# A change to a kernel

A Trainium2 kernel in raw Bass for eight cores. Each change is traced through the code before it is run; then its result is given, and at the end why.

## The inputs

From the reference program:

~~~python
kernel_name = 'mk_sandwich_d1_jaxref_2048_ee11a4'
def setup_inputs(seed: int = 0):
    np.random.seed(seed)
    _w = jnp.asarray
    def _L0_attn_setup():
        import jax, jax.numpy as jnp
        import numpy as np
        B, T, C = (4, 4096, 2048)
        def _scan_op(a, bb):
            g_i, v_i = a
            g_j, v_j = bb
            return (g_j * g_i, g_j * v_i + v_j)
        key = jax.random.key(seed)
        k1, k2 = jax.random.split(key)
        x = jax.random.normal(k1, (B, T, C), dtype=jnp.float32)
        W = jax.random.normal(k2, (2 * C, C), dtype=jnp.float32) * (1.0 / np.sqrt(C))
        b = jnp.zeros((2 * C,), dtype=jnp.float32)
        return {'x': x, 'W': W, 'b': b}
    _L0_attn_in = _L0_attn_setup()
    def _L0_ffn_setup():
        import jax, jax.numpy as jnp
        import numpy as np
        B, S, D, H = (8, 4096, 2048, 5120)
        def ternarize_weight(w):
            abs_mean = jnp.maximum(jnp.mean(jnp.abs(w)), 1e-05)
            thr = 0.7 * abs_mean
            one = jnp.ones((), dtype=w.dtype)
            q = jnp.where(w > thr, one, jnp.where(w < -thr, -one, jnp.zeros((), dtype=w.dtype)))
            return w + jax.lax.stop_gradient(q * abs_mean - w)
        key = jax.random.key(seed)
        k1, k2, k3 = jax.random.split(key, 3)
        x = jax.random.normal(k1, (B, S, D), dtype=jnp.float32)
        w_fc = jax.random.normal(k2, (H, D), dtype=jnp.float32) / np.sqrt(D).astype(np.float32)
        w_proj = jax.random.normal(k3, (D, H), dtype=jnp.float32) / np.sqrt(H).astype(np.float32)
        return {'x': x, 'w_fc': w_fc, 'w_proj': w_proj}
    _L0_ffn_in = _L0_ffn_setup()
    _d = {
        "L0_attn_x": _L0_attn_in["x"],
        "L0_attn_W": _L0_attn_in["W"],
        "L0_attn_b": _L0_attn_in["b"],
        "L0_ffn_w_fc": _L0_ffn_in["w_fc"],
        "L0_ffn_w_proj": _L0_ffn_in["w_proj"],
    }
    _x0 = _d["L0_attn_x"]
    _d["L0_attn_x"] = jax.random.normal(jax.random.fold_in(jax.random.key(seed), 1), (16, 2048, 2048), dtype=_x0.dtype)
    del _x0
    return _d
~~~

## The kernel

This version passes the check below. Parts that the changes do not touch are left out, as marked.

~~~python
import contextlib
import numpy as np
import concourse.bass as bass
import concourse.mybir as mybir
from concourse.bass_utils import run_bass_kernel_spmd
F32 = mybir.dt.float32
BF16 = mybir.dt.bfloat16
FP8 = mybir.dt.float8e4
AF = mybir.ActivationFunctionType
ALU = mybir.AluOpType
AX = mybir.AxisListType
T, C, D, H = 4096, 2048, 4096, 5120
SEQ = 2048
EPS = 1e-5
P = 128
KC = C // P
NP = C // P
CHA = 256
NA = T // CHA
TA = CHA // P
CHF = 512
NF = T // CHF
TF = CHF // P
HT = H // P
NCB = C // 512
HG = 2
NW = 5
# ... lines 28 to 34 stand in the diff
    def __init__(self, sem):
        self.sem, self.n, self.todo, self.seen = sem, 0, [], {}
# ... lines 37 to 42 stand in the diff
                continue
            self.seen[sem.name] = v
            self.todo.append(lambda e, sem=sem, v=v: e.wait_ge(sem, v))
    def do(self, f, *marks):
        self.wait(*marks)
        self.n += 1
        sem = self.sem
        self.todo.append(lambda e: f(e).then_inc(sem, 1))
        return (sem, self.n)
    def quiet(self, f, *marks):
        self.wait(*marks)
        self.todo.append(f)
    def dma(self, slot, f, *marks):
        self.wait(*marks)
        slot.n += 16
        sem, n = slot.sem, slot.n
        self.todo.append(lambda e: f(e).then_inc(sem, 16))
        return (sem, n)
# ... lines 61 to 63 left out
class Slot:
    def __init__(self, sem):
        self.sem, self.n = sem, 0
class op:
    @staticmethod
    def activation(*a, **k):
        return lambda e: e.activation(*a, **k)
    @staticmethod
    def bn_aggr(*a, **k):
        return lambda e: e.bn_aggr(*a, **k)
    @staticmethod
    def bn_stats(*a, **k):
        return lambda e: e.bn_stats(*a, **k)
# ... lines 77 to 80 left out
    def dma_start(*a, **k):
        return lambda e: e.dma_start(*a, **k)
    @staticmethod
    def matmul(*a, **k):
        return lambda e: e.matmul(*a, **k)
    @staticmethod
    def memset(*a, **k):
        return lambda e: e.memset(*a, **k)
    @staticmethod
    def scalar_tensor_tensor(*a, **k):
        return lambda e: e.scalar_tensor_tensor(*a, **k)
# ... lines 92 to 98 left out
    def tensor_scalar(*a, **k):
        return lambda e: e.tensor_scalar(*a, **k)
    @staticmethod
    def tensor_tensor(*a, **k):
        return lambda e: e.tensor_tensor(*a, **k)
# ... lines 104 to 109 left out
def build_program():
    nc = bass.Bass("TRN2", target_bir_lowering=False)
    x_d = nc.dram_tensor("x", [T // P, P, C], F32, kind="ExternalInput").ap()
    w_d = nc.dram_tensor("W", [NP, 2, 2, P, 8 * P], F32, kind="ExternalInput").ap()
    bT_d = nc.dram_tensor("bT", [P, D // P], F32, kind="ExternalInput").ap()
    wfc_d = nc.dram_tensor("wfc", [HT, 2, P, 8 * P], F32, kind="ExternalInput").ap()
    wpj_d = nc.dram_tensor("wpj", [2, HH, 2, P, 2 * 512], F32, kind="ExternalInput").ap()
    id32_d = nc.dram_tensor("id32", [P, P], F32, kind="ExternalInput").ap()
# ... lines 118 to 123 stand in the diff
    sem = lambda n: est.enter_context(nc.semaphore(n))
    slots = lambda n, k: [Slot(sem(f"{n}{i}")) for i in range(k)]
    with est:
        PE, DVE, ACT, POOL, SP = (Line(sem("s_" + n)) for n in ("pe", "dve", "act", "pool", "sp"))
        def sb(stack, n, s, d):
# ... lines 129 to 170 stand in the diff
        bankB = [psB[:, i * 512:(i + 1) * 512] for i in range(4)]
        ra = contextlib.ExitStack()
# ... lines 173 to 184 stand in the diff
        wq = sb(rf, "wq", [P, HT, KC * P], QDT)
# ... lines 186 to 208 stand in the diff
        d_xr = slots("d_xr", 2)
        d_xb = slots("d_xb", 2)
        d_st = slots("d_st", 2)
        d_q7 = slots("d_q7", 2)
        d_q = slots("d_q", 3)
        d_wq = slots("d_wq", 10)
        d_wp = slots("d_wp", 7)
        d_hs = slots("d_hs", NST)
# ... lines 217 to 224 stand in the diff
        x1_mark = {}
        def next_bank():
            n = ring["at"] % ring["of"]
            ring["at"] += 1
            return ("AB"[n // 4], n % 4), (bankA + bankB)[n]
        xnT_mark = {k: [] for k in range(NA)}
        xnT_free = [None, None]
# ... lines 232 to 238 stand in the diff
            t = DVE.do(op.bn_aggr(sm["mv1"][:, :], st1[:, :]), t, free["nm1"])
# ... lines 240 to 246 stand in the diff
                op0=ALU.mult, op1=ALU.mult), t_rs, free["rs1"])
            t = ACT.do(op.activation(out=xn[:, :], in_=src[:, :], func=AF.Identity,
# ... lines 249 to 291 stand in the diff
        q_free = [None] * 3
        nslab = [0]
        def slab_load(src, n=3):
            i = nslab[0] % n
            nslab[0] += 1
            t = SP.dma(d_w[i], op.dma_start(out=stage[i], in_=src), slab_free[i])
            return i, t
        acc_free = [None]
        phase = [""]
        half = [False]
# ... lines 302 to 311 left out
        def tern_pass(srcs, thr, nthr, dst, marks, share):
            phase[0] = "tern"
            ahead = []
            def lower(n, i, t):
                k = n % 3
                if share:
                    t = ACT.do(op.activation(out=qst[k][:, :], in_=stage[i], func=AF.Sign, scale=1.0 - 2.0 ** -24,
                                             bias=thr, saturate=False), t, q_free[k])
# ... lines 320 to 323 left out
            for n in range(len(srcs)):
# ... lines 325 to 334 left out
                else:
# ... lines 336 to 338 left out
                    t = DVE.do(op.scalar_tensor_tensor(
                        out=qst[k][:, :], in0=stage[i], scalar=thr, in1=qst[k][:, :],
                        op0=ALU.is_gt, op1=ALU.add, saturate=False), t)
                slab_free[i] = done = t
                half[0] = True
                yield
                half[0] = False
                if ahead:
                    low = lower(n + 1, *ahead[0])
                yield
            store(len(srcs) - 1, done)
        def mean_abs(n, am, thr, nthr):
# ... lines 351 to 360 stand in the diff
            bank_free[key] = t
            t = DVE.do(op.tensor_scalar(out=amc[thr][:, :], in0=amc[am][:, :], scalar1=0.7,
                                        scalar2=None, op0=ALU.mult), t)
            t = DVE.do(op.tensor_scalar(out=amc[nthr][:, :], in0=amc[thr][:, :], scalar1=-1.0,
                                        scalar2=None, op0=ALU.mult), t)
            DVE.wait(t)
            ACT.wait(t)
        def prep_fc():
            fcs = [wfc_d[ht, k] for ht in range(HT) for k in range(2)]
            yield from abs_pass(fcs)
# ... lines 371 to 374 left out
        q7_done = []
        def prep_pj(start):
# ... lines 377 to 379 left out
            t = DVE.do(op.tensor_scalar(out=amc["amsq_pj"][:, :], in0=amc["am_pj"][:, :],
                                        scalar1=amc["am_pj"][:, :], scalar2=None, op0=ALU.mult))
            DVE.wait(t, start)
            ACT.wait(start)
# ... lines 384 to 387 left out
            def lower(n, i, t):
                return ACT.do(op.activation(out=q4_half(n), in_=stage[i], func=AF.Sign, scale=1.0 - 2.0 ** -24,
                                            bias=amc["thr_pj"][:, :], saturate=False), t, *q7_free[(n // 2) % 2])
# ... lines 391 to 397 left out
            for n in range(len(pjs)):
# ... lines 399 to 405 left out
                dst = q4_half(n)
# ... lines 407 to 434 left out
        def w_load():
            for n, (j, r, k) in enumerate(w_todo):
                w_prefetch(n, NW)
                i, t = w_ahead.pop(0)
                dst = wt[:, j, r, k * 1024:(k + 1) * 1024]
                if r == 0:
                    t = DVE.do(op.tensor_copy(out=dst, in_=stage[i]), t)
                else:
                    t = ACT.do(op.copy(out=dst, in_=stage[i]), t)
                slab_free[i] = t
                w_mark[j, r, k] = t
# ... lines 446 to 462 stand in the diff
                if k == 0:
                    PE.wait(w_mark[j, role, 0], w_mark[j, role, 1])
                for ct in range(KC):
                    f = op.matmul(
                        bank[:, role * CHA:(role + 1) * CHA], wt[:, j, role, ct * P:(ct + 1) * P],
                        xnT[k % 2][:, ct, :], start=(ct == 0), stop=(ct == KC - 1))
                    if role == 1 and ct == KC - 1:
                        t = PE.do(f)
                    else:
                        PE.quiet(f)
# ... lines 473 to 497 stand in the diff
            for j in pairs:
                i = hid(k, j)
                PE.wait(hT_mark[k, j], *(bank_free["B", b] for b in range(4)), t_const)
                t = PE.do(op.transpose(
                    psB[:, j * P:(j + 1) * P], hT(k, j, tt * P, (tt + 1) * P), id32[:, :]))
# ... lines 503 to 548 stand in the diff
        nhst, nz = [0], [0]
        z_free = [None] * NZ
        fc_read, wx_mark = {}, {}
        st_end = [None]
        def wq_load(g):
            wq_mark[g] = SP.dma(
                d_wq[g], op.dma_start(out=wq[:, 4 * g:4 * g + 4, :], in_=qfc_d[4 * g:4 * g + 4].rearrange("a p c -> p a c")),
# ... lines 556 to 573 left out
        def fc(q, ht):
            key, bank = next_bank()
            PE.wait(bank_free[key], wq_mark[ht // 4], *xn1T_mark[q])
# ... lines 577 to 591 left out
            t = ACT.do(op.activation(out=hst_of(q, i)[:, :, ht % HG, :],
                                     in_=zb[z][:, :].rearrange("p (a b) -> p a b", a=TF),
                                     func=AF.Square), t, *hst_free[i])
            z_free[z] = t
            if ht % HG == HG - 1:
                h_store(q, i, ht - 1, t)
        K2, T2 = KC // 2, CHF // 2
        def wq_of(g, r, c):
            return wq[:, g + HH * (r - 1), (c - 1) * K2 * P:c * K2 * P]
# ... lines 601 to 607 stand in the diff
            DVE.do(op.tensor_tensor(out=wq_of(g, 1, 2), in0=wq_of(g, 1, 2), in1=wq_of(g, 2, 2), op=ALU.subtract,
                                    saturate=False), wx_mark[g], fc_read[g + HH])
            wx_mark[g] = DVE.do(op.tensor_tensor(out=wq_of(g, 2, 1), in0=wq_of(g, 1, 1), in1=wq_of(g, 2, 1),
                                                 op=ALU.subtract, saturate=False))
# ... lines 612 to 618 stand in the diff
        t_mark = {}
        def t_make(q):
            x, o = xn1T[q % 2], xn1T[(q + 1) % 2]
            at["t"] = {3: b_of(o, 1, 1), 1: b_of(o, 1, 2), 7: b_of(o, 2, 1), 4: b_of(o, 2, 2), 6: tx[:, :, :],
                       5: b_of(x, 2, 2), 2: b_of(x, 1, 1)}
            DVE.wait(fc_read[HT - 1], st_end[0], *xn1T_mark[q])
            for m, a, b, o in ((3, (1, 2), (2, 2), ALU.subtract), (1, (1, 1), (2, 2), ALU.add),
                               (7, (2, 1), (2, 2), ALU.add), (4, (2, 1), (1, 1), ALU.subtract),
                               (6, (1, 1), (1, 2), ALU.add)):
                t_mark[q, m] = DVE.do(op.tensor_tensor(out=at["t"][m], in0=b_of(x, *a), in1=b_of(x, *b), op=o))
        def seven(q, g):
# ... lines 630 to 636 left out
            def add(r, c, bank, t, o=ALU.add):
# ... lines 638 to 651 left out
            for m in (3, 1, 5, 7, 4, 2, 6):
                key, bank = next_bank()
                PE.wait(bank_free[key], t_mark.get((q, m)), wx_mark[g], wx_mark[g + 1])
# ... lines 655 to 665 left out
                if m == 1:
                    DVE.wait(put(1, 1, bank, t))
# ... lines 668 to 674 left out
                if m == 4:
                    DVE.wait(put(2, 1, bank, t))
# ... lines 677 to 685 left out
                yield
            st_end[0] = t
        NPR = T // P // 2
        w7_mark = {}
        W7_AT = {2: 0, 5: 1, 6: 2, 7: 3, 4: 4, 3: 5, 1: 6}
        pc_free = []
        a_at, a_mark = {}, {}
        s_free, s_mark, nsum = [[], []], {}, [0]
        y_free = [[], []]
# ... lines 695 to 701 stand in the diff
            a_at[p, r, c] = i
            a_mark[p, r, c] = SP.dma(d_pc[i], op.dma_start(
                out=pc[i][:, :, :], in_=h_d[t][:, (c - 1) * HH * P:c * HH * P].rearrange("p (a b) -> p a b", a=HH)),
                *marks, *h_mark[t // TF])
        def a_of(p, rc):
            return pc[a_at[p, rc // 10, rc % 10]]
        def a_sum(p, m, a, b, o):
# ... lines 709 to 714 left out
        def product(p, m, use):
            raw = {3: 11, 4: 22}.get(m)
            if raw:
                lhs = a_of(p, raw)
                PE.wait(a_mark[p, raw // 10, raw % 10])
            else:
                i, t = s_mark[p, m]
                lhs = hsum[i]
                PE.wait(t)
            PE.wait(w7_mark[m])
            for c in range(2):
# ... lines 726 to 732 stand in the diff
                        PE.quiet(f)
                bank_free[key] = use(c, bank, t)
            if not raw:
                s_free[i] = [t]
            return t
        y_mark = {}
        def y_at(r, h, c):
            return y[r - 1][:, ((h - 1) * 2 + c) * 512:((h - 1) * 2 + c + 1) * 512]
        def y_set(r, h, c, bank, t):
            y_mark[r, h, c] = ACT.do(op.copy(out=y_at(r, h, c), in_=bank), t, *y_free[r - 1])
            return y_mark[r, h, c]
        def y_add(r, h, c, bank, t, how="add", last=False):
# ... lines 745 to 755 left out
        def use1(c, bank, t):
            m = y_set(1, 1, c, bank, t)
            DVE.wait(m)
# ... lines 759 to 764 left out
        def use4(c, bank, t):
            m = y_set(2, 1, c, bank, t)
            DVE.wait(m)
# ... lines 768 to 773 left out
        def xb_load(t):
            for i in range(2):
                k = nxb[0] % 2
                nxb[0] += 1
                xb_mark[t, i] = SP.dma(d_xb[k], op.dma_start(out=xb[k][:, :], in_=x1_d[t][:, i * 1024:(i + 1) * 1024]),
                                       xb_free[k], x1_mark[t])
        def ln4(t, r, pieces):
            m = DVE.do(op.bn_aggr(sm["mv4"][:, :], st4[r - 1][:, :]), *(y_mark[r, h, c] for h in (1, 2) for c in (0, 1)),
                       free["bs4"])
            st4_free[r - 1] = m
            m = DVE.do(op.tensor_scalar(out=s1["ve4"][:, :], in0=sm["mv4"][:, 1:2],
# ... lines 785 to 791 stand in the diff
            mb = DVE.do(op.scalar_tensor_tensor(
                out=s1["bs4"][:, :], in0=sm["mv4"][:, 0:1], scalar=-1.0, in1=s1["sc4"][:, :],
                op0=ALU.mult, op1=ALU.mult), m, free["bs4"])
            w = 1024 // pieces
            for i in range(2):
                x = xb[i]
                for j in range(pieces):
                    c = slice(j * w, (j + 1) * w)
                    cy = slice(i * 1024 + j * w, i * 1024 + (j + 1) * w)
                    m = ACT.do(op.activation(out=x[:, c], in_=x[:, c], func=AF.Identity,
                                             bias=s1["bs4"][:, :]), mb, xb_mark[t, i])
# ... lines 803 to 839 left out
        def step(g, n=1):
            for _ in range(n):
                if g is None or next(g, "end") == "end":
                    return
# ... lines 844 to 846 left out
        PREP = prep_fc()
# ... lines 848 to 853 left out
        t_a = SP.dma(d_xin, op.dma_start(out=xin[:, :], in_=x_d[0]))
        t_b = SP.dma(d_xb[0], op.dma_start(out=xr[:, :], in_=x_d[1]))
        w_prefetch(0, 3)
        wl = w_load()
        free["xin"] = t_a = ln_norm(xin, ln_stats(xin, t_a))
        ln_transpose(0, t_a)
        slab_free[3] = slab_free[4] = t_b = ln_norm(xr, ln_stats(xr, t_b))
        step(wl, 1)
        ln_transpose(1, t_b)
# ... lines 863 to 939 stand in the diff
        def prep_two(rate):
            prep_steps(PREP2, rate)
            if half[0]:
# ... lines 943 to 1009 stand in the diff
        for s in d_st:
            SP.wait((s.sem, s.n))
            POOL.wait((s.sem, s.n))
        with nc.Block() as block:
            @block.sync
            def _(e):
                SP.play(e)
            @block.tensor
            def _(e):
                PE.play(e)
            @block.vector
            def _(e):
                DVE.play(e)
            @block.scalar
            def _(e):
                ACT.play(e)
            @block.gpsimd
            def _(e):
                POOL.play(e)
    return nc
def kernel(L0_attn_x, L0_attn_W, L0_attn_b, L0_ffn_w_fc, L0_ffn_w_proj):
# ... lines 1031 to 1036 left out
    bT = c(b.reshape(D // P, P).T)
# ... lines 1038 to 1042 left out
        in_maps.append(dict(x=xs, W=Wl, bT=bT, wfc=wfcl, wpj=wpjl, id32=id32))
# ... lines 1044 to 1046 left out
~~~

## The check

Each version is built for the chip and then run in the instruction-level simulator with its race detector on. The run must end, and the outputs must be finite and agree with the reference within bounds. A version can fail by a data race, a semaphore race, a deadlock, NaN or inf, wrong values, a read of memory that it has not written, or a refusal by the build. The simulator fills memory that was never written with NaN and refuses most reads of bytes that still belong to an earlier tile.

## Change 1, to the kernel above

~~~diff
--- before.py
+++ after.py
@@ -28,7 +28,7 @@
 NST = 4
 NPC = 5
 HH = HT // 2
-NS = 10
+NS = 14
 NZ = 7
 QDT = FP8
 class Line:
@@ -37,6 +37,9 @@
     def wait(self, *marks):
         for m in marks:
             if m is None:
+                continue
+            if isinstance(m, list):
+                self.wait(*m)
                 continue
             sem, v = m
             if self.seen.get(sem.name, 0) >= v:
@@ -118,6 +121,7 @@
     out_d = nc.dram_tensor("out", [T // P, P, C], F32, kind="ExternalOutput").ap()
     x1_d = nc.dram_tensor("x1_s", [T // P, P, C], F32).ap()
     qfc_d = nc.dram_tensor("qfc_s", [HT, P, KC * P], QDT).ap()
+    xh_d = nc.dram_tensor("xh_s", [T // P, P, C], BF16).ap()
     w7_d = nc.dram_tensor("w7_s", [7, P, 2, HH, 512], QDT).ap()
     h_d = nc.dram_tensor("h_s", [T // P, P, HT * P], BF16).ap()
     est = contextlib.ExitStack()
@@ -129,42 +133,45 @@
             return stack.enter_context(nc.sbuf_tensor(n, s, d))
         bT = sb(est, "bT_sb", [P, D // P], F32)
         id32 = sb(est, "id32_sb", [P, P], F32)
-        ones = sb(est, "ones", [P, P], F32)
         mhalf = sb(est, "mhalf", [P, 1], F32)
-        amc = {n: sb(est, n, [P, 1], F32) for n in
-               ("am_fc", "thr_fc", "nthr_fc", "am_pj", "thr_pj", "nthr_pj", "amsq_pj", "red")}
+        def columns(name, names, w):
+            t = sb(est, name, [P, w * len(names)], F32)
+            return {n: t[:, w * i:w * i + w] for i, n in enumerate(names)}
+        amc = columns("amc", ("am_fc", "thr_fc", "nthr_fc", "am_pj", "thr_pj", "nthr_pj", "amsq_pj", "red"), 1)
         acc = sb(est, "acc", [P, 80], F32)
         st1 = sb(est, "st1", [P, 24], F32)
         st2 = sb(est, "st2", [P, 24], F32)
-        st4 = [sb(est, f"st4_{i}", [P, 24], F32) for i in range(2)]
-        sm = {n: sb(est, n, [P, 2], F32) for n in ("mv1", "mv2", "mv4")}
-        s1 = {n: sb(est, n, [P, 1], F32) for n in
-              ("ve1", "rs1", "nm1", "ve2", "rs2", "nm2", "ve4", "rs4", "sc4", "bs4")}
+        st4 = [st1, st2]
+        sm = columns("sm", ("mv1", "mv2", "mv3", "mv4"), 2)
+        s1 = columns("s1", ("ve1", "rs1", "nm1", "ve2", "rs2", "nm2", "ve3", "rs3", "nm3", "ve4", "rs4", "sc4", "bs4"), 1)
         cm = contextlib.ExitStack()
         xin = sb(cm, "xin", [P, C], F32)
         xn = sb(cm, "xn", [P, C], BF16)
         slab = [sb(cm, f"slab{i}", [P, 1024], F32) for i in range(3)]
         xr = sb(cm, "xr", [P, C], F32)
         qst = [sb(cm, f"qst{i}", [P, 1024], QDT) for i in range(3)]
+        xn3 = sb(cm, "xn3", [P, C], BF16)
         cm.close()
         cp = contextlib.ExitStack()
         xb = [sb(cp, f"xb{i}", [P, C // 2], F32) for i in range(2)]
         y = [sb(cp, f"y{i}", [P, C], F32) for i in range(2)]
         hs1 = sb(cp, "hs1", [P, HH, P], BF16)
+        pc_b = [sb(cp, f"pc{i}", [P, HH, P], BF16) for i in range(3, NPC)]
         cp.close()
         cw = contextlib.ExitStack()
         sb(cw, "gap0", [P, 12 * 1024], FP8)
         xr2 = sb(cw, "xr2", [P, C], F32)
-        gt2 = sb(cw, "gt2", [P, CHA], F32)
-        vt2 = sb(cw, "vt2", [P, CHA], F32)
-        sb(cw, "gap1", [P, 10 * 1024], FP8)
-        hTx = sb(cw, "hTx", [P, 3, CHA], F32)
+        sb(cw, "gap1", [P, 12 * 1024], FP8)
+        NX = 4
+        hTx = sb(cw, "hTx", [P, NX, CHA], F32)
         cw.close()
         cf = contextlib.ExitStack()
-        sb(cf, "gap2", [P, 24 * 1024], FP8)
+        wx1 = sb(cf, "wx1", [P, 4, 3, 1024], QDT)
+        sb(cf, "gap2", [P, 12 * 1024], FP8)
         hst_b = [sb(cf, f"hst_b{i}", [P, TF, HG, P], BF16) for i in range(NST)]
+        wx2 = sb(cf, "wx2", [P, 1, 3, 1024], QDT)
         cf.close()
-        sb(est, "below", [P, 35 * 1024], FP8)
+        sb(est, "below", [P, 39 * 1024], FP8)
         psA = [est.enter_context(nc.psum_tensor(f"psA{i}", [P, 512], F32)) for i in range(4)]
         psB = est.enter_context(nc.psum_tensor("psB", [P, 2048], F32))
         bankA = [t[:, :] for t in psA]
@@ -173,12 +180,9 @@
         wt = sb(ra, "wt", [P, NP, 2, KC * P], BF16)
         xnT = [sb(ra, f"xnT{i}", [P, KC, CHA], BF16) for i in range(2)]
         gt = [sb(ra, f"gt{i}", [P, CHA], F32) for i in range(2)]
-        vt = [sb(ra, f"vt{i}", [P, CHA], F32) for i in range(2)]
-        NHT = 22
+        NHT = 21
         hTr = sb(ra, "hTr", [P, NHT, CHA], F32)
         ra.close()
-        gt.append(gt2)
-        vt.append(vt2)
         rf = contextlib.ExitStack()
         xn1T0 = sb(rf, "xn1T0", [P, KC, CHF], BF16)
         zb = [sb(rf, f"zb{i}", [P, CHF], F32) for i in range(NZ)]
@@ -186,23 +190,33 @@
         xn1T1 = sb(rf, "xn1T1", [P, KC, CHF], BF16)
         q4 = [sb(rf, f"q4_{i}", [P, 4, 512], QDT) for i in range(2)]
         q5 = [sb(rf, f"q5_{i}", [P, 5, 512], QDT) for i in range(2)]
-        sb(rf, "gap", [P, 1024], FP8)
         tx = sb(rf, "tx", [P, KC // 2, CHF // 2], BF16)
-        wx = sb(rf, "wx", [P, NS, 3, KC * P // 2], QDT)
+        wx0 = sb(rf, "wx0", [P, 9, 3, 1024], QDT)
         rf.close()
         xn1T = [xn1T0, xn1T1]
+        wx = [t[:, g] for t, n in ((wx0, 9), (wx1, 4), (wx2, 1)) for g in range(n)]
         rh = contextlib.ExitStack()
         sb(rh, "gap3", [P, 126 * 1024], FP8)
         hst_a = [sb(rh, f"hst_a{i}", [P, TF, HG, P], BF16) for i in range(NST)]
         rh.close()
         rp = contextlib.ExitStack()
-        pc = [sb(rp, f"pc{i}", [P, HH, P], BF16) for i in range(3)]
+        pc = [sb(rp, f"pc{i}", [P, HH, P], BF16) for i in range(3)] + pc_b
         hs0 = sb(rp, "hs0", [P, HH, P], BF16)
-        pc += [sb(rp, f"pc{i}", [P, HH, P], BF16) for i in range(3, NPC)]
-        w7 = {m: sb(rp, f"w7_{m}", [P, 2, HH, 512], QDT) for m in (1, 5, 7, 4, 2, 6, 3)}
+        w7 = {}
+        w7_half = lambda m, c: w7.__setitem__((m, c), sb(rp, f"w7_{m}{c}", [P, HH, 512], QDT))
+        w7_half(6, 1)
+        for m in (3, 4, 1, 2):
+            w7_half(m, 0)
+            w7_half(m, 1)
+        w7_half(6, 0)
+        sb(rp, "gap4", [P, 6 * 1024], FP8)
+        for m in (5, 7):
+            w7_half(m, 0)
+            w7_half(m, 1)
         rp.close()
         hsum = [hs0, hs1]
         d_c = slots("d_c", 1)[0]
+        d_xh = slots("d_xh", 1)[0]
         d_w = slots("d_slab", NW)
         d_xin = slots("d_xin", 1)[0]
         d_tr = slots("d_tr", 2)
@@ -217,8 +231,7 @@
         d_pc = slots("d_pc", NPC)
         SP.dma(d_c, op.dma_start(out=bT[:, :], in_=bT_d[:, :]))
         t_const = SP.dma(d_c, op.dma_start(out=id32[:, :], in_=id32_d[:, :]))
-        DVE.do(op.memset(ones[:, :], 1.0))
-        t_ones = DVE.do(op.memset(mhalf[:, :], -0.5))
+        t_half = DVE.do(op.memset(mhalf[:, :], -0.5))
         ring = {"at": 0, "of": 4}
         bank_free = {("A", i): None for i in range(4)} | {("B", i): None for i in range(4)}
         wt_read = {}
@@ -232,7 +245,7 @@
         xn1T_mark = {q: [] for q in range(NF)}
         xn1T_free = [None, None]
         free = {"xin": None, "xn": None, "nm1": None, "rs1": None, "rs2": None, "nm2": None,
-                "xr": None, "rs4": None, "sc4": None, "bs4": None}
+                "xn3": None, "nm3": None, "rs3": None, "xr": None, "rs4": None, "sc4": None, "bs4": None}
         def ln_stats(src, t_in):
             for j in range(4):
                 t = DVE.do(op.bn_stats(st1[:, 6 * j:6 * j + 6], src[:, 512 * j:512 * j + 512]), t_in)
@@ -240,7 +253,7 @@
             t = DVE.do(op.tensor_scalar(out=s1["ve1"][:, :], in0=sm["mv1"][:, 1:2], scalar1=EPS,
                                         scalar2=None, op0=ALU.add), t)
             return POOL.do(op.tensor_tensor(out=s1["rs1"][:, :], in0=s1["ve1"][:, :], in1=mhalf[:, :],
-                                            op=ALU.pow), t, t_ones, free["rs1"])
+                                            op=ALU.pow), t, t_half, free["rs1"])
         def ln_norm(src, t_rs):
             t = DVE.do(op.scalar_tensor_tensor(
                 out=s1["nm1"][:, :], in0=sm["mv1"][:, 0:1], scalar=-1.0, in1=s1["rs1"][:, :],
@@ -249,43 +262,35 @@
                                      bias=s1["nm1"][:, :], scale=s1["rs1"][:, :]), t, free["xn"])
             free["nm1"] = free["rs1"] = t
             return t
-        def row_of(n):
-            if n < T // P:
-                k, tt = divmod(n, TA)
-                return (x_d[n], None, xnT[k % 2][:, :, tt * P:(tt + 1) * P], d_tr[k % 2],
-                        lambda: xnT_free[k % 2], xnT_mark[k])
-            n -= T // P
-            q, tt = divmod(n, TF)
-            return (x1_d[n], n, xn1T[q % 2][:, :, tt * P:(tt + 1) * P], d_tr[q % 2],
-                    lambda: xn1T_free[q % 2], xn1T_mark[q])
         def ln_transpose(n, t):
-            _, _, dst, slot, dst_free, marks = row_of(n)
-            t = SP.dma(slot, op.dma_start(out=dst, in_=xn[:, :], transpose=True), t, dst_free())
+            k, tt = divmod(n, TA)
+            t = SP.dma(d_tr[k % 2], op.dma_start(out=xnT[k % 2][:, :, tt * P:(tt + 1) * P], in_=xn[:, :],
+                                                 transpose=True), t, xnT_free[k % 2])
             free["xn"] = t
-            marks.append(t)
+            xnT_mark[k].append(t)
         def ln_load(n):
-            src, row, _, _, _, _ = row_of(n)
-            return SP.dma(d_xin, op.dma_start(out=xin[:, :], in_=src), free["xin"],
-                          None if row is None else x1_mark[row])
-        hold, held = [False], []
+            return SP.dma(d_xin, op.dma_start(out=xin[:, :], in_=x_d[n]), free["xin"])
         def rows():
-            last = 2 * (T // P)
             t_in = ln_load(TA)
             yield
-            for n in range(TA, last):
+            for n in range(TA, T // P):
                 t = ln_stats(xin, t_in)
                 yield
                 t = ln_norm(xin, t)
                 free["xin"] = t
                 yield
-                if n + 1 < last:
+                if n + 1 < T // P:
                     t_in = ln_load(n + 1)
                 yield
-                if hold[0]:
-                    held.append((n, t))
-                else:
-                    ln_transpose(n, t)
+                ln_transpose(n, t)
                 yield
+        xh_mark = {}
+        def x3_load(q):
+            for tt in range(TF):
+                n = q * TF + tt
+                xn1T_mark[q].append(SP.dma(d_tr[q % 2], op.dma_start(
+                    out=xn1T[q % 2][:, :, tt * P:(tt + 1) * P], in_=xh_d[n], transpose=True),
+                    xh_mark[n], xn1T_free[q % 2]))
         qfc_mark = {}
         stage = [s[:, :] for s in slab] + [xr[:, 0:1024], xr[:, 1024:2048]]
         slab_free = [None] * NW
@@ -351,10 +356,12 @@
             t = DVE.do(op.tensor_reduce(out=amc["red"][:, :], in_=acc[:, 0:n], axis=AX.X, op=ALU.add),
                        (ACT.sem, ACT.n))
             acc_free[0] = t
+            ones = stage[0][:, 0:P]
+            t = DVE.do(op.memset(ones, 1.0), slab_free[0])
             yield
             key, bank = next_bank()
-            t = PE.do(op.matmul(bank[:, 0:1], ones[:, :], amc["red"][:, :], start=True, stop=True),
-                      t, t_ones, bank_free[key])
+            slab_free[0] = t = PE.do(op.matmul(bank[:, 0:1], ones, amc["red"][:, :], start=True, stop=True),
+                                     t, bank_free[key])
             yield
             t = DVE.do(op.tensor_scalar(out=amc[am][:, :], in0=bank[:, 0:1], scalar1=1.0 / (H * C),
                                         scalar2=EPS, op0=ALU.mult, op1=ALU.max), t)
@@ -446,17 +453,16 @@
                 if k == 1:
                     yield
         hT_mark = {}
-        NX = 3
         hT_free = [None] * (NHT + NX)
-        gv_free = [None, None, None]
-        gv_at, ngv = {}, [0]
+        gt_free = [None, None]
+        gt_at, ngt = {}, [0]
         def hid(k, j):
             n = k * NP + j
             return NHT + n if n < NX else (n - NX) % NHT
         def hT(k, j, a, b):
             i = hid(k, j)
             return hTr[:, i, a:b] if i < NHT else hTx[:, i - NHT, a:b]
-        def gemm1(k, j, third=False):
+        def gemm1(k, j):
             key, bank = next_bank()
             PE.wait(bank_free[key], *xnT_mark[k])
             for role in range(2):
@@ -473,25 +479,25 @@
             wt_read[j] = t
             if j == NP - 1:
                 xnT_free[k % 2] = t
-            n = 2 if third else ngv[0] % 2
-            ngv[0] += not third
-            gv_at[k, j] = n
-            t1 = ACT.do(op.activation(out=gt[n][:, :], in_=bank[:, 0:CHA], func=AF.Sigmoid,
-                                      bias=bT[:, j:j + 1]), t, t_const, gv_free[n])
-            t = ACT.do(op.activation(out=vt[n][:, :], in_=bank[:, CHA:2 * CHA], func=AF.Tanh,
-                                     bias=bT[:, NP + j:NP + j + 1]), t)
-            bank_free[key] = t
-            return t
-        def scan(k, j, t):
-            n, i = gv_at[k, j], hid(k, j)
+            return key, bank, t
+        def scan(k, j, key, bank, t):
+            n, i = ngt[0] % 2, hid(k, j)
+            ngt[0] += 1
             if k % (SEQ // CHA) == 0:
                 init, t0 = 0.0, None
             else:
                 init, t0 = hT(k - 1, j, CHA - 1, CHA), hT_mark[k - 1, j]
+            ACT.do(op.activation(out=gt[n][:, :], in_=bank[:, 0:CHA], func=AF.Sigmoid,
+                                 bias=bT[:, j:j + 1]), t, t_const, gt_free[n])
+            t = ACT.do(op.activation(out=hT(k, j, 0, CHA), in_=bank[:, CHA:2 * CHA], func=AF.Tanh,
+                                     bias=bT[:, NP + j:NP + j + 1]), hT_free[i])
+            bank_free[key] = t
+            return lambda: scan_do(k, j, n, init, t, t0)
+        def scan_do(k, j, n, init, t, t0):
             t = DVE.do(op.tensor_tensor_scan(
-                out=hT(k, j, 0, CHA), data0=gt[n][:, :], data1=vt[n][:, :], initial=init,
-                op0=ALU.mult, op1=ALU.add), t, t0, hT_free[i])
-            gv_free[n] = t
+                out=hT(k, j, 0, CHA), data0=gt[n][:, :], data1=hT(k, j, 0, CHA), initial=init,
+                op0=ALU.mult, op1=ALU.add), t, t0)
+            gt_free[n] = t
             hT_mark[k, j] = t
         t_trans = {}
         def trans(k, tt, pairs):
@@ -503,46 +509,63 @@
                 t_trans[k, tt] = t
                 if tt == TA - 1:
                     hT_free[i] = t
-        def ln2(k):
-            for tt in range(TA):
-                row = k * TA + tt
-                if tt == TA - 1:
-                    trans(k, tt, range(NP))
-                    yield
-                other = k == 0 and tt == 1
-                buf = xr2 if other else xr
+        class Back:
+            def __init__(self, k):
+                self.k, self.t, self.buf, self.t_x = k, {}, {}, {}
+            def x(self, tt):
+                row = self.k * TA + tt
+                other = self.k == 0 and tt == 1
+                self.buf[tt] = xr2 if other else xr
                 before = slab_free[0:2] if other else [free["xr"], slab_free[3], slab_free[4]]
-                t_x = POOL.dma(d_xr[other], op.dma_start(out=buf[:, :], in_=x_d[row]), *before)
-                yield
-                t = t_trans[k, tt]
+                self.t_x[tt] = POOL.dma(d_xr[other], op.dma_start(out=self.buf[tt][:, :], in_=x_d[row]), *before)
+            def s(self, tt):
                 for j in range(4):
-                    tb = DVE.do(op.bn_stats(st2[:, 6 * j:6 * j + 6], psB[:, 512 * j:512 * j + 512]), t)
+                    tb = DVE.do(op.bn_stats(st2[:, 6 * j:6 * j + 6], psB[:, 512 * j:512 * j + 512]),
+                                t_trans[self.k, tt])
                 t = DVE.do(op.bn_aggr(sm["mv2"][:, :], st2[:, :]), tb)
                 t = DVE.do(op.tensor_scalar(out=s1["ve2"][:, :], in0=sm["mv2"][:, 1:2], scalar1=EPS,
                                             scalar2=None, op0=ALU.add), t)
-                t = POOL.do(op.tensor_tensor(out=s1["rs2"][:, :], in0=s1["ve2"][:, :], in1=mhalf[:, :],
-                                             op=ALU.pow), t, t_ones, free["rs2"])
-                yield
-                tn = DVE.do(op.scalar_tensor_tensor(
+                self.t[tt] = POOL.do(op.tensor_tensor(out=s1["rs2"][:, :], in0=s1["ve2"][:, :], in1=mhalf[:, :],
+                                                      op=ALU.pow), t, t_half, free["rs2"])
+            def t_(self, tt):
+                buf = self.buf[tt]
+                self.tn = DVE.do(op.scalar_tensor_tensor(
                     out=s1["nm2"][:, :], in0=sm["mv2"][:, 0:1], scalar=-1.0, in1=s1["rs2"][:, :],
-                    op0=ALU.mult, op1=ALU.mult), t, free["nm2"])
+                    op0=ALU.mult, op1=ALU.mult), self.t[tt], free["nm2"])
                 t = DVE.do(op.scalar_tensor_tensor(
                     out=buf[:, :], in0=psB[:, :], scalar=s1["rs2"][:, :], in1=buf[:, :],
-                    op0=ALU.mult, op1=ALU.add), t_x)
+                    op0=ALU.mult, op1=ALU.add), self.t_x[tt])
                 for b in range(4):
                     bank_free["B", b] = t
-                free["rs2"] = t
-                yield
+                free["rs2"] = self.t[tt] = t
+            def b(self, tt):
+                row, buf = self.k * TA + tt, self.buf[tt]
                 t = ACT.do(op.activation(out=buf[:, :], in_=buf[:, :], func=AF.Identity,
-                                         bias=s1["nm2"][:, :]), t)
-                free["nm2"] = t
-                DVE.wait(tn)
-                x1_mark[row] = POOL.dma(d_st[other], op.dma_start(out=x1_d[row], in_=buf[:, :]), t)
-                if other:
-                    slab_free[0] = slab_free[1] = x1_mark[row]
+                                         bias=s1["nm2"][:, :]), self.t[tt])
+                free["nm2"] = self.t[tt] = t
+                DVE.wait(self.tn)
+                x1_mark[row] = POOL.dma(d_st[buf is xr2], op.dma_start(out=x1_d[row], in_=buf[:, :]), t)
+            def s3(self, tt):
+                for j in range(4):
+                    t = DVE.do(op.bn_stats(st2[:, 6 * j:6 * j + 6], self.buf[tt][:, 512 * j:512 * j + 512]), self.t[tt])
+                t = DVE.do(op.bn_aggr(sm["mv3"][:, :], st2[:, :]), t, free["nm3"])
+                t = DVE.do(op.tensor_scalar(out=s1["ve3"][:, :], in0=sm["mv3"][:, 1:2], scalar1=EPS,
+                                            scalar2=None, op0=ALU.add), t)
+                self.t[tt] = POOL.do(op.tensor_tensor(out=s1["rs3"][:, :], in0=s1["ve3"][:, :], in1=mhalf[:, :],
+                                                      op=ALU.pow), t, t_half, free["rs3"])
+            def n3(self, tt):
+                row, buf = self.k * TA + tt, self.buf[tt]
+                t = DVE.do(op.scalar_tensor_tensor(
+                    out=s1["nm3"][:, :], in0=sm["mv3"][:, 0:1], scalar=-1.0, in1=s1["rs3"][:, :],
+                    op0=ALU.mult, op1=ALU.mult), self.t[tt], free["rs3"])
+                t = ACT.do(op.activation(out=xn3[:, :], in_=buf[:, :], func=AF.Identity,
+                                         bias=s1["nm3"][:, :], scale=s1["rs3"][:, :]), t, free["xn3"])
+                free["nm3"] = free["rs3"] = t
+                free["xn3"] = xh_mark[row] = POOL.dma(d_xh, op.dma_start(out=xh_d[row], in_=xn3[:, :]), t)
+                if buf is xr2:
+                    slab_free[0] = slab_free[1] = [x1_mark[row], t]
                 else:
-                    free["xr"] = x1_mark[row]
-                yield
+                    free["xr"] = [x1_mark[row], t]
         wq_mark = {}
         hst_free = [[] for _ in range(NST)]
         h_mark = {q: [] for q in range(NF)}
@@ -601,7 +624,7 @@
         def wx_make(g, *marks):
             DVE.wait(wq_mark[g // 4], wq_mark[(g + HH) // 4], *marks)
             for n, (a, b) in enumerate((((1, 1), (2, 2)), ((1, 1), (1, 2)), ((2, 1), (2, 2)))):
-                t = DVE.do(op.tensor_tensor(out=wx[:, g, n, :], in0=wq_of(g, *a), in1=wq_of(g, *b), op=ALU.add,
+                t = DVE.do(op.tensor_tensor(out=wx[g][:, n, :], in0=wq_of(g, *a), in1=wq_of(g, *b), op=ALU.add,
                                             saturate=False))
             wx_mark[g] = t
         def wx_place(g):
@@ -612,7 +635,7 @@
         def w_operand(g, m, ct):
             c = slice(ct * P, (ct + 1) * P)
             if m in (1, 5, 2):
-                return wx[:, g, {1: 0, 5: 1, 2: 2}[m], c]
+                return wx[g][:, {1: 0, 5: 1, 2: 2}[m], c]
             return wq_of(g, *{3: (1, 1), 4: (2, 2), 7: (1, 2), 6: (2, 1)}[m])[:, c]
         def b_of(x, r, c):
             return x[:, (r - 1) * K2:r * K2, (c - 1) * T2:c * T2]
@@ -695,7 +718,9 @@
         xb_free, xb_mark, nxb = [None, None], {}, [0]
         st4_free = [None, None]
         def w7_load(m, *marks):
-            w7_mark[m] = SP.dma(d_wp[m - 1], op.dma_start(out=w7[m][:, :, :, :], in_=w7_d[W7_AT[m]]), *marks, *q7_done)
+            for c in range(2):
+                w7_mark[m] = SP.dma(d_wp[m - 1], op.dma_start(out=w7[m, c][:, :, :], in_=w7_d[W7_AT[m]][:, c]),
+                                    *marks, *q7_done)
         def a_load(p, r, c):
             i, marks = pc_free.pop(0)
             t = 2 * p + r - 1
@@ -726,7 +751,7 @@
                 key, bank = next_bank()
                 PE.wait(bank_free[key])
                 for ht in range(HH):
-                    f = op.matmul(bank, lhs[:, ht, :], w7[m][:, c, ht, :], start=(ht == 0), stop=(ht == HH - 1))
+                    f = op.matmul(bank, lhs[:, ht, :], w7[m, c][:, ht, :], start=(ht == 0), stop=(ht == HH - 1))
                     if ht == HH - 1:
                         t = PE.do(f)
                     else:
@@ -785,7 +810,7 @@
                                         scalar1=amc["amsq_pj"][:, :], scalar2=EPS,
                                         op0=ALU.mult, op1=ALU.add), m)
             m = POOL.do(op.tensor_tensor(out=s1["rs4"][:, :], in0=s1["ve4"][:, :], in1=mhalf[:, :],
-                                         op=ALU.pow), m, t_ones, free["rs4"])
+                                         op=ALU.pow), m, t_half, free["rs4"])
             m = DVE.do(op.tensor_scalar(out=s1["sc4"][:, :], in0=s1["rs4"][:, :],
                                         scalar1=amc["am_pj"][:, :], scalar2=None, op0=ALU.mult), m, free["sc4"])
             free["rs4"] = m
@@ -863,77 +888,81 @@
         step(wl, 1)
         ROWS = rows()
         step(ROWS)
-        back = None
-        def back_slot(k, j):
-            n = {0: 1, 3: 1, 4: 1, 5: 1, 7: 1, 8: 1, 10: 1, 11: 1}.get(j, 0)
-            if j < 3:
-                trans(k, 0, [13 + j])
-            step(back, n)
-        def back_late(j):
-            if j == 6:
-                step(back)
+        BACK = {0: "x0", 2: "s0", 3: "t0", 4: "b0", 5: "q0", 6: "n0", 7: "x1 s1", 10: "t1", 11: "b1", 12: "q1", 13: "n1"}
+        def back_do(back, parts):
+            for p in parts.split():
+                part = {"x": back.x, "s": back.s, "t": back.t_, "b": back.b, "q": back.s3, "n": back.n3}[p[0]]
+                part(int(p[1]))
+        def back_slot(back, j):
+            if j < 2:
+                trans(back.k, 0, [13 + j])
+            back_do(back, BACK.get(j, ""))
+        def back_late(back, j):
+            if j == 1:
+                trans(back.k, 0, [15])
+            if j == 5:
+                trans(back.k, 1, range(NP))
         AHEAD = 9
         for j in range(NP):
             step(ROWS, {0: 2, 1: 2, 2: 2, 3: 2, 12: 1, 13: 1, 14: 1}.get(j, 0))
             step(wl, 2)
             if j >= 13:
                 trans(0, 0, range(11) if j == 13 else [j - 3])
-            tv = gemm1(0, j)
-            scan(0, j, tv)
+            scan(0, j, *gemm1(0, j))()
             if j >= NP - AHEAD:
-                tv = gemm1(1, j - (NP - AHEAD))
-                scan(1, j - (NP - AHEAD), tv)
-        back = ln2(0)
+                scan(1, j - (NP - AHEAD), *gemm1(1, j - (NP - AHEAD)))()
+        back = Back(0)
         late = []
         for j in range(AHEAD, NP):
             n = j - AHEAD
             step(ROWS, {0: 2, 2: 2, 3: 1}.get(n, 0))
             if n == 0:
                 trans(0, 0, [13, 14, 15])
-            step(back, {0: 1, 1: 1, 2: 2, 3: 1, 4: 1, 5: 1, 6: 1}.get(n, 0))
+            back_do(back, {0: "x0 x1", 1: "s0", 2: "t0 b0", 3: "q0", 4: "s1 n0", 5: "t1", 6: "b1"}.get(n, ""))
+            late.append((j, gemm1(1, j)))
             if n == 2:
-                gv_free[2] = slab_free[2]
-            tv = gemm1(1, j, third=(n == 2))
-            late.append((j, tv))
-            if n == 2:
-                step(back)
+                trans(0, 1, range(NP))
+                free["xn3"] = t_trans[0, 1]
             if n >= 2:
-                for m, tv in late:
-                    scan(1, m, tv)
+                for m, g in late:
+                    scan(1, m, *g)()
                 late = []
-            if n == 2:
-                slab_free[2] = gv_free[2]
         q_free = [t_trans[0, 1]] * 3
-        back = ln2(1)
         for k in range(2, NA):
             last = k == NA - 1
             for j in range(NP):
-                if k == 2 and j < 3:
-                    if j == 2:
-                        trans(1, 0, range(NP))
-                    step(back, j == 0)
-                else:
-                    back_slot(k - 1, j)
+                if k == 2 and j == 0:
+                    first, back = back, Back(1)
+                    back_do(first, "q1")
+                    trans(1, 0, range(13))
+                if k == 2 and j == 1:
+                    back_do(first, "n1")
+                back_slot(back, j)
                 if j >= 13:
                     trans(k, 0, range(11) if j == 13 else [j - 3])
                 if last:
-                    if j == 2:
+                    if j == 4:
                         xn1T_free[0] = wt_read[1]
-                    step(ROWS, {2: 2, 3: 1, 4: 2, 6: 1, 7: 1, 8: 2, 10: 1, 11: 1, 12: 2}.get(j, 0))
-                elif j in (1, 2, 3, 4, 7, 8, 9, 10) or k == NA - 2 and j in (12, 13, 14):
+                        x3_load(0)
+                elif j in (0, 1, 2, 3, 8, 9, 10, 11):
                     step(ROWS)
+                twice = phase[0] == "tern" and j in (13, 15)
                 if phase[0] != "tern":
                     step(PREP)
-                elif j in (0, 2, 5, 6, 9, 11, 12, 13, 14, 15):
+                elif j in (1, 4, 6, 9, 11, 13, 14, 15):
                     step(PREP)
                 if last and j in (11, 13):
                     wq_load((j - 11) // 2)
-                tv = gemm1(k, j)
-                if half[0]:
-                    step(PREP)
-                back_late(j)
-                scan(k, j, tv)
-            back = ln2(k)
+                g = gemm1(k, j)
+                back_late(back, j)
+                do = scan(k, j, *g)
+                for _ in range(1 + twice):
+                    if half[0]:
+                        step(PREP)
+                    if _ < twice:
+                        step(PREP)
+                do()
+            back = Back(k)
         drain(PREP)
         xn1T_free[1] = wt_read[NP - 1]
         PREP2 = prep_pj(wt_read[NP - 1])
@@ -943,67 +972,66 @@
                 step(PREP2)
         for ht in range(HT):
             if ht < NP:
-                back_slot(NA - 1, ht)
+                back_slot(back, ht)
                 if ht == NP - 1:
-                    a_end = (PE.sem, PE.n), (DVE.sem, DVE.n), (ACT.sem, ACT.n)
-            if ht >= 2 and ht % 2 == 0 and ht <= 32:
-                step(ROWS)
+                    a_end = (PE.sem, PE.n), (DVE.sem, DVE.n), (ACT.sem, ACT.n), *q_free
+            if ht == 6:
+                x3_load(1)
             if ht % 4 == 1 and ht < 32:
                 wq_load(2 + ht // 4)
-            if ht >= 17 and ht % 2 == 1:
-                if ht < 37:
-                    wx_make((ht - 17) // 2, *a_end)
-            if ht >= HT - NS:
-                wx_place(ht - (HT - NS))
+            if 17 <= ht < 17 + NS:
+                wx_make(ht - 17, *a_end)
+            if ht >= 30:
+                wx_place(ht - 30)
             prep_two(0.9)
             fc(0, ht)
-            back_late(ht)
+            back_late(back, ht)
         q7_free[0] = q7_free[1] = [m for f in hst_free for m in f]
         hst_free = [[free["xr"]] + f for f in hst_free]
         ring["of"], ring["at"] = 8, 0
         plain = list(range(NS, HH)) + list(range(HH + NS, HT))
-        FIRST = 4
+        FIRST = 2
         for q in range(1, NF):
             last = q == NF - 1
             if last:
                 drain(PREP2)
             t_make(q)
+            if q == 1:
+                for g in range(HT - 30, NS):
+                    wx_place(g)
             for ht in plain[:FIRST]:
                 fc(q, ht)
-            hold[0] = True
             for g in range(0, NS, 2):
-                if g in (2, 4, 6, 8):
-                    step(ROWS, {2: 1, 4: 2, 6: 1, 8: 1}[g])
                 for n, _ in enumerate(seven(q, g)):
                     if not last and n < 6:
-                        prep_two(0.3 if phase[0] == "abs" else 0.24)
-            hold[0] = False
+                        prep_two(0.33 if phase[0] == "abs" else 0.27)
             xn1T_free[(q + 1) % 2] = st_end[0]
             if last:
                 pc_free += [(i, [st_end[0]]) for i in range(3)]
-                w7_load(3, st_end[0], *a_end)
                 for r, c in ((1, 1), (2, 2), (1, 2)):
                     a_load(0, r, c)
-                for m in (1, 7, 6):
-                    w7_load(m, st_end[0])
+                    if r == c == 1:
+                        w7_load(3, st_end[0])
+                for m in (1, 5, 7):
+                    w7_load(m, st_end[0], *a_end)
             for n, ht in enumerate(plain[FIRST:]):
                 if not last:
                     if n == 0:
-                        ln_transpose(*held.pop())
-                    step(ROWS, {2: 2, 3: 1, 5: 1, 6: 2, 7: 1, 9: 1, 10: 2, 11: 1}.get(n, 0))
-                    prep_two(1.3 if phase[0] == "abs" else 0.69)
-                elif n == 8:
-                    w7_load(5, fc_read[HH - 1])
+                        x3_load(q + 1)
+                    prep_two(1.4 if phase[0] == "abs" else 0.75)
+                elif n == 6:
+                    w7_load(4, fc_read[HH - 1])
                 fc(q, ht)
         m_end = fc_read[HT - 1]
-        w7_load(4, m_end)
+        z_end = (ACT.sem, ACT.n)
+        h_end = [m for f in hst_free for m in f]
         w7_load(2, m_end)
-        z_end = (ACT.sem, ACT.n)
-        pc_free += [(3, [z_end]), (4, [z_end])]
+        w7_load(6, m_end, z_end)
+        pc_free += [(3, [*h_end, st_end[0]]), (4, [*h_end, st_end[0]])]
         a_load(0, 2, 1)
-        s_free = [[z_end], [m for f in hst_free for m in f]]
-        xb_free = [free["xin"], free["xin"]]
-        y_free = [[free["xn"], *slab_free[:3]], [free["xn"], *slab_free[:3]]]
+        s_free = [[z_end], h_end]
+        xb_free = [st_end[0], st_end[0]]
+        y_free = [[st_end[0], *slab_free[:3]], [st_end[0], *slab_free[:3]]]
         a_sum(0, 1, 11, 22, ALU.add)
         for p in range(NPR):
             pair(p)
~~~

### Trace

1. Inventory, in diff order.
- NS goes 10→14, and `wait` accepts lists. DRAM `xh_s` is added.
- Small columns are packed and `ones` is dropped. `xn3` is added, `pc3/pc4` move to the low area, `vt/gt2/vt2` go, `hTx` has 4 slots, `wx` is split in three, "below" is 39 KiB.
- `NHT` is 21, `w7` is laid out by halves, `d_xh` is added.
- `row_of` and `hold` go. `rows` covers only x, and `x3_load` transposes `xh_d`.
- `mean_abs` builds ones in `stage[0]`.
- `gemm1/scan`: Tanh writes straight to hT.
- `ln2` becomes `Back` with parts x, s, t, b, q, n.
- `wx[g]`, the `w7_load` halves, the main schedule, `wx_place`, FIRST and the tail marks change.

2. Space. The cm stack is xin 8192 + xn 4096 + slabs 12288 + xr 8192 + qst 3072 + xn3 4096 = 39936 = 39·1024. cp is 8+16+5+10 = 39 KiB, cw 12+8+12+4 = 36, cf 12+12+8+3 = 35. ra is 128+16+2+21 = 167 KiB, rf 16+14+80+16+4+5+4+27 = 166, rp 15+5+10+80+10+6+40 = 166. The fixed part is 128+512+4+32+320+96+96+32+52 = 1272 B. The total is 206·1024+1272 = 212216 B, under the about 208 KiB (224−16 KiB) that the Trainium skill's SBUF page leaves. It fits.

3. Aliases in the low area, in KiB: xin 0-8, xn 8-12, slab0 12-16, slab1 16-20, slab2 20-24, xr 24-32, qst 32-35, xn3 35-39. xr2 is 12-20, which is slab0 and slab1. hTx is 32-36, wx1 0-12, hst_b 24-32, wx2 32-35.

4. Does Tanh overwrite a state column still needed? Slots repeat after 21. (1,9) is n=25 and takes slot 0 from (0,4), whose last column DVE scan (1,4) reads. ACT waits `hT_free[i]` for the PE reader only, but the Sigmoid ahead of it waits `gt_free[n]`, the scan two back, here (1,7), which is later than (1,4) on DVE. A middle case, (k+1,5) over (k,0), comes after `back_late` issues `trans(k, 1, ...)`. The order holds.

5. hTx slot 3 against xn3: `free["xn3"] = t_trans[0, 1]` covers PE. The DVE init reads precede the `nm3` instruction that ACT waits for. Closed.

6. Late scans at n=0,1,2 hold three of four A banks, and `bank_free[key]` is set in `scan` before a fourth is taken. `trans(0, 1, ...)` follows t0 at n=2. No bank clash.

7. wx: `wx_make(ht - 17)` runs g=0..13. g=13 at ht=30 needs wq groups 3 and 8, loaded by ht=25. `wx_place` does 0..9 at ht 30..39 and 10..13 after `t_make(1)`, each behind `fc_read[g+HH]`. wx2 over qst is covered by `*q_free` in `a_end`; wx1 over xn by the PE mark that waited for the transposes. These agree.

8. w7: (3) lies on wq rows 0-9 after st_end; (4) on rows 10-19 at n=6, after fc 19 (plain[2:] is 16,17,18,19,34,35,36,37,38,39); (1) on rows 20-29; (2) on rows 30-39 after m_end; (6) on xn1T1 and zb with m_end and z_end; (5) and (7) on q4/q5, tx and wx0 with a_end, st_end and q7_done. Only the second half's mark is kept, which is the full count. Sound.

9. Who protects xr2 until row 1 is finished? Before, `ln2` set `slab_free[0] = slab_free[1] = x1_mark[row]` in the same part as the store, reached at n=6 of the late loop, before k=2. Now `b` does not set it; only `n3` does: `slab_free[0] = slab_free[1] = [x1_mark[row], t]`. For Back(0), row 1:
- n=6 runs "b1";
- k=2, j=0 runs `back_do(first, "q1")`;
- k=2, j=1 runs `back_do(first, "n1")`.
Between the last two, at k=2, j=0, `if phase[0] != "tern": step(PREP)` runs with phase "". PREP is `prep_fc`, which starts with `abs_pass(fcs)`. Its body is left out, but its slabs come through `slab_load`, whose only guard is `slab_free[i]`.

10. Which slab does that first load take? `slab_load` uses `nslab[0] % n`. The weight loads number NP·2·2 = 64, so if they all go through this counter (the prefetch body is left out), the next index with n=3 is 64 % 3 = 1, slab1, the upper half of xr2. `slab_free[1]` then still holds the last `w_load` copy's mark, older than the POOL load of x row 1. A second load ahead would take slab2, and a third slab0.

11. Could something else order it? The SP load is issued at j=0. The ACT read `in_=buf[:, :]` of n3 is issued at j=1 and nothing makes SP wait for it; no SP wait at j=0 can name a later ACT instruction. The DVE bn_stats of q1 and the POOL store to `x1_d[row]` have no path to the slab load either: `x1_mark[1]` is not in slab_free yet. So an SP write to KiB 16-20 is unordered with reads of the same bytes by DVE and the store. That is a data race, and it can also damage row 1's values.

12. Remaining: `x3_load` issues four transposes on one `d_tr` slot with no wait for one another between them, and readers wait `*xn1T_mark[q]`, values +16, +32, +48, +64. The Trainium skill's DMA page warns that DMAs in flight sharing a semaphore can fill each other's counts; the last wait covers the data, but the first three may be ambiguous, a possible semaphore race. It would first arise at k=15, far later. All transposes stay on SP, so one stream.

13. `mean_abs`: ones in `stage[0]` waits slab_free[0] and frees it by the matmul mark. Fine. Nested lists are handled by the recursive `wait`.

14. Weighing. The slab reuse at k=2, j=0 comes first, and its bytes overlap whenever the first PREP step loads slab 0 or 1; the count gives slab 1. Only the unseen body of `abs_pass` or of the prefetch could avert it. The x3_load waits rank second. The forecast is a data race on xr2.

Verdict before the run: it fails with a data race (chance of passing: 19 in 100).

### Result

The version failed with a data race.

~~~text
RaceCondition: Single-core race (core 0)
WRITE(slab1) without proper synchronization with prior op WRITE(xr2) that updates d_xr1 to 16, but this WRITE only waited on d_xr1 >= 0. Both are SDMA packets (numbered per (queue, engine) ring, over the whole run, in the order their producers registered them): prior is packets on SWDGE queue 0 (qPoolDynamic) engines 0,1,2,3,4,5,6,7,8,9,10,11,12,13,14,15 (#1 on engine 0); current is packets on HWDGE queue of SP (qSPDynamicHW) engines 0,1,2,3,4,5,6,7,8,9,10,11,12,13,14,15 (#79 on engine 0): different DMA queues, and nothing but a waited semaphore orders packets across queues. Remedy: wait the e [cut]
Prior Instruction I-32080 :  PL DMACopy out=[dt.float32@xr2_set:[[2048, 128], [1, 2048]]] in=[dt.float32@x_set+262144:[[2048, 128], [1, 2048]]] queue=qPoolDynamic mode=Copy oob_is_err=True cce_op=AluOpType.bypass single_packet=False ant_dge_precooked=False  update:S[d_xr1]+=16
Current Instruction I-189 :  SP DMACopy out=[dt.float32@slab1_set:[[1024, 128], [1, 1024]]] in=[dt.float32@wfc_set:[[1024, 128], [1, 1024]]] queue=qSPDynamicHW mode=Copy oob_is_err=True cce_op=AluOpType.bypass single_packet=False ant_dge_precooked=True  update:S[d_slab1]+=16
~~~

## Trying a fix

Steps 9 to 11 found it: the current write is SP's first `wfc` load into `slab1`, the prior one the POOL load of `xr2`, `d_xr1` 16 against 0. A repair must run "n1" before `step(PREP)`. Step 12's partial `d_tr` counts are dropped too.

~~~diff
--- before.py
+++ after.py
@@ -289,7 +289,8 @@
             for tt in range(TF):
                 n = q * TF + tt
-                xn1T_mark[q].append(SP.dma(d_tr[q % 2], op.dma_start(
+                t = SP.dma(d_tr[q % 2], op.dma_start(
                     out=xn1T[q % 2][:, :, tt * P:(tt + 1) * P], in_=xh_d[n], transpose=True),
-                    xh_mark[n], xn1T_free[q % 2]))
+                    xh_mark[n], xn1T_free[q % 2])
+            xn1T_mark[q].append(t)
         qfc_mark = {}
         stage = [s[:, :] for s in slab] + [xr[:, 0:1024], xr[:, 1024:2048]]
@@ -934,8 +935,6 @@
                 if k == 2 and j == 0:
                     first, back = back, Back(1)
-                    back_do(first, "q1")
+                    back_do(first, "q1 n1")
                     trans(1, 0, range(13))
-                if k == 2 and j == 1:
-                    back_do(first, "n1")
                 back_slot(back, j)
                 if j >= 13:
~~~

With "q1 n1" at j=0, `slab_free[0]` and `slab_free[1]` name the row 1 store and the last ACT read before PREP loads a slab; the ACT read follows the `xr2` load and DVE reads. The readers of `xn1T` wait once, for all four transposes. No memory is added and no wait cycle arises. A second fault in the new tail or in left-out lines remains the main risk. Chance of passing: 77 in 100.

The patched version passed the check.

The run confirms that row 1's "n1", issued before the first `step(PREP)`, closes the race; the patched version was not run on a chip. It cures the fault. It gives up one slot of spacing between "q1" and "n1", and by the code "b1 q1 n1" at n=6 of the late loop should also serve, though no run tried it. The need for the `x3_load` hunk is not shown by a run. For the data, `fc` already waited for the full count.

## Why change 1 failed

Only a waited semaphore orders packets across queues; the message says so, and the Trainium skill's DMA page agrees. Before the change, `ln2` set `slab_free[0] = slab_free[1] = x1_mark[row]` in its store part, before k reached 2, so any later `slab_load` waited for row 1. A chip would be exposed too: the load may overwrite half of row 1 before its statistics, normalisation or store have read it.

The trace in hindsight. The forecast of the trace was right, and steps 9 to 11 decided it. Step 10 rested on left-out bodies for the slab index; the message confirms slab1. Step 11 named the DVE, ACT and store reads; the message names the fill of `xr2`, the first of the unordered accesses to those bytes.

Step 12 is a doubt, not a shown second hazard; the reported race came before the waits it names. No wait for the one before stands between the four transposes, which is why step 12 suspected the first three waits. The data is safe all the same, because `fc` waits for all of `*xn1T_mark[q]`, the full count included, before it reads. The patched version drops those three waits, so its run does not test them.

Step 4 miscounts: the scans run (1,7), (0,15), (1,8), (1,9), so the scan two back from (1,9) is (0,15), not (1,7). It is still later than (1,4) on DVE, so that step's conclusion holds.

To carry over. When a buffer gains a later reader and its release moves to a later part, list every step of the schedule between the old and the new release point, and check that none allocates an alias of it from the stale mark.
